# A change to a kernel

A Trainium2 kernel in raw Bass. Each change is traced through the code before it is run; then its result is given, and at the end why.

## The inputs

From the reference program:

~~~python
kernel_name = 'mk_adaln_d2_jaxref_r8_752cd1'
~~~

The reference program's inputs, by name, type and shape:

~~~text
L0_attn_x: float32 [4, 256, 256]
L0_attn_Wq: float32 [256, 2048]
L0_attn_Wk: float32 [256, 2048]
L0_attn_Wv: float32 [256, 2048]
L0_attn_Wz: float32 [256, 2048]
L0_attn_Wa: float32 [256, 16]
L0_attn_Wb: float32 [256, 16]
L0_attn_conv_q_w: float32 [2048, 4]
L0_attn_conv_k_w: float32 [2048, 4]
L0_attn_conv_v_w: float32 [2048, 4]
L0_attn_norm_w: float32 [2048]
L0_attn_Wout: float32 [2048, 256]
L0_ffn_lut: float32 [16]
L0_ffn_gate_idx: int32 [688, 256]
L0_ffn_up_idx: int32 [688, 256]
L0_ffn_down_idx: int32 [256, 688]
L0_c: float32 [4, 256]
L0_wmod: float32 [256, 1536]
L1_attn_wq_codes: float32 [256, 2048]
L1_attn_wq_scales: float32 [8, 2048]
L1_attn_bq: float32 [2048]
L1_attn_wk_codes: float32 [256, 2048]
L1_attn_wk_scales: float32 [8, 2048]
L1_attn_bk: float32 [2048]
L1_attn_wv_codes: float32 [256, 2048]
L1_attn_wv_scales: float32 [8, 2048]
L1_attn_bv: float32 [2048]
L1_attn_wo_codes: float32 [2048, 256]
L1_attn_wo_scales: float32 [64, 256]
L1_attn_bo: float32 [256]
L1_ffn_norm_w: float32 [256]
L1_ffn_gate_w: float32 [32, 256]
L1_ffn_w13: float32 [32, 256, 256]
L1_ffn_w2: float32 [32, 128, 256]
L1_ffn_shared_gate_w: float32 [256, 128]
L1_ffn_shared_up_w: float32 [256, 128]
L1_ffn_shared_down_w: float32 [128, 256]
L1_c: float32 [4, 256]
L1_wmod: float32 [256, 1536]
~~~

## The kernel

This version passes the check below. Parts that the changes do not touch are left out, as marked.

~~~python
from contextlib import ExitStack
import concourse.bass as bass
from concourse import mybir
ALU = mybir.AluOpType
ACT = mybir.ActivationFunctionType
AX = mybir.AxisListType
F32 = mybir.dt.float32
F32R = mybir.dt.float32r
I32 = mybir.dt.int32
U32 = mybir.dt.uint32
P = 128
B, S, D = 4, 256, 256
T = B * S
KC = D // P
NT = T // P
H, HD, TAPS = 16, 128, 4
PAD = TAPS - 1
BAND = T + B * PAD
INTER, LUT = 688, 16
MT = -(-INTER // P)
# ... lines 21 to 28 stand in the diff
SLOTS = E * CAP
NOWHERE = 1 << 20
RING, WRING = 6, 4
HALF = CAP // 2
QKV = 3 * KC * P
EW = 3 * D
SCALE = float(HD) ** -0.5
# ... lines 36 to 39 left out
M_CW, M_NW, M_WBA, M_BQKV, M_BO, M_RMS, M_GW = 0, 192, 208, 272, 320, 322, 324
# ... lines 41 to 46 left out
def build(nc, a, out, b_rows, code_rows):
    ctx = ExitStack()
    slot_rows = nc.dram_tensor("slot_rows", (SLOTS, ROW), F32, kind="Internal").ap()
    out_rows = nc.dram_tensor("out_rows", (T * TOPK, D), F32, kind="Internal").ap()
    named = {}
    def sg(name):
        name = REUSED.get(name, name)
        if name not in named:
            named[name] = ctx.enter_context(nc.semaphore(name))
        return named[name]
# ... lines 57 to 63 left out
    def at(name, n):
        return sg(name), n + (H if name in REUSED else 0)
    def rows_back(t):
        if t < RING:
            return sg(f"moe_xb{t}"), 16 * (-(-(E - t) // RING) + 1)
        return sg(f"moe_w{t - RING}"), 16 * (E // WRING + 1)
    def sb(name, cols, dt=F32):
        return ctx.enter_context(nc.sbuf_tensor(name, [P, cols], dt))[:, :]
# ... lines 72 to 75 left out
    with ctx:
        psum = ctx.enter_context(nc.psum_tensor("psum", [P, 8 * 512], F32))[:, :]
        def bank(i, n=512):
            return psum[:, i * 512:i * 512 + n]
        x_t, h_t = sb("x_t", KC * T), sb("h_t", KC * T)
# ... lines 81 to 86 stand in the diff
        iota_e, tok_id = cst[:, C_IOTA:C_IOTA + E], cst[:, C_TOK:C_TOK + NT]
        small = sb("small", 680)
        used = [0]
        def few(n):
            v = small[:, used[0]:used[0] + n]
            used[0] += n
            assert used[0] <= 640
            return v
        mod = [few(6 * KC * B), few(6 * KC * B)]
        msgn, mabs = few(6 * KC * B), few(6 * KC * B)
        stat, rstd, neg_half = few(NT), few(NT), few(2 * NT)
        ct = [few(KC * B), few(KC * B)]
        a_tok, a_head = few(H * NT), few(NT)
        ssq_s, rqk0, rqk1 = few(2 * NT), few(2 * NT), few(2 * NT)
# ... lines 101 to 109 stand in the diff
            o, v = base, []
            for n in sizes:
                v.append(of[:, o:o + n])
                o += n
            assert o <= ARENA, o
# ... lines 115 to 134 stand in the diff
        p0, p1 = carve(512, 512, base=10 * T)
        pt_h, pt_l = carve(4 * 512, 4 * 512, base=11 * T, of=arena_r)
        code, scl, w10, w11 = carve(QKV, QKV, QKV, QKV, base=15 * T)
        wqh0, wqh1, wql0, wql1 = carve(QK, QK, QK, QK, base=15 * T + 4 * QKV, of=arena_r)
        (wo_c,) = carve(H * D, base=15 * T + 4 * QKV + 4 * QK)
# ... lines 140 to 143 left out
        (xr, we0, we1, we2, we3) = carve(KC * T, EW, EW, EW, EW, base=5 * T)
        we = [we0, we1, we2, we3]
        moe_tiles = carve(*[2 * ROW] * RING, *[2 * CAP] * 2, *[CAP] * 4, *[2 * D] * RING, T, D, base=10 * T)
# ... lines 147 to 154 stand in the diff
            for n in sizes:
                v.append(G[:, o:o + n])
                o += n
# ... lines 158 to 163 stand in the diff
            return v.rearrange("p (b s) -> p b s", b=B)
        def by_tile(v, n=P):
# ... lines 166 to 170 left out
        def modv(l, w, k, b):
            c = (w * KC + k) * B + b
            return mod[l][:, c:c + 1]
        SA, CA, GA, SB_, CB, GB = range(6)
# ... lines 175 to 185 left out
        def var_pe(pe, tag):
# ... lines 187 to 191 left out
            i.then_inc(norm(tag, "rows")[0], 1)
            pe.wait_ge(*norm(tag, "rows_sb"))
# ... lines 194 to 200 left out
        def square_act(act, tag, src, ready):
            for k in range(KC):
                act.wait_ge(*norm(*ready, k))
                nc.scalar.activation(chunk(ln_sq, k), chunk(src, k), ACT.Square).then_inc(norm(tag, "sq")[0], 1)
# ... lines 205 to 209 left out
        def stat_dve(dve, tag, eps):
            dve.wait_ge(*norm(tag, "rows"))
            nc.vector.tensor_copy(ln_b[0:2 * NT, 0:P], bank(2)[0:2 * NT, 0:P]).then_inc(norm(tag, "rows_sb")[0], 1)
            dve.wait_ge(*norm(tag, "var"))
            nc.vector.tensor_scalar(stat, bank(3)[:, 0:NT], 1.0 / D, eps, ALU.mult, ALU.add).then_inc(norm(tag, "stat")[0], 1)
# ... lines 215 to 242 left out
        def residual_dve(dve, done, l, w, y, k):
            for b in range(B):
# ... lines 245 to 255 stand in the diff
            return psum[:, 4 * 512 + i * P:4 * 512 + i * P + P]
        def s_seam(b):
            return psum[:, 4 * 512 + T + b * PAD:4 * 512 + T + b * PAD + PAD]
        def turns0(eng, turn):
# ... lines 260 to 273 left out
        def since(h, n):
            return not isinstance(h, int) or h >= n
# ... lines 276 to 278 left out
        def _(sp):
            sp.dma_start(ct[0], a["c0"]).then_inc(sg("in_c"), 16)
            sp.dma_start(ct[1], a["c1"]).then_inc(sg("in_c"), 16)
            sp.dma_start(x_t, a["x"]).then_inc(sg("in_x"), 16)
            sp.dma_start(cst, a["cst"]).then_inc(sg("in_cst"), 16)
            sp.dma_start(wmod[0], a["wmod0"]).then_inc(sg("in_wmod0"), 16)
# ... lines 285 to 300 stand in the diff
                sp.dma_start(gate[:, 0:T], b_rows[bass.ds(h, 1), :].broadcast_to([P, T])).then_inc(sg("a0_b"), 16)
                for s in "qk":
                    if since(h, 1):
# ... lines 304 to 306 left out
                    sp.dma_start(sw[s][64:128, :], c_[s][0:64, :]).then_inc(sg("a0_sw_" + s), 16)
# ... lines 308 to 318 stand in the diff
                             nil.unsqueeze(1).broadcast_to([P, T * TOPK // (H * P), D])).then_inc(sg("moe_fill"), 16)
# ... lines 320 to 324 left out
                turn(2 * i + 1, i, 1, True)
# ... lines 326 to 337 stand in the diff
                for g in range(4):
# ... lines 339 to 349 left out
            for e in range(WRING):
                sp.dma_start(we[e], a["w_moe"][e]).then_inc(sg(f"moe_w{e}"), 16)
            sp.wait_ge(sg("attn_out"), 2 * KC)
            sp.dma_start(wsh, a["w_moe"][E]).then_inc(sg("moe_wsh"), 16)
            def load_rows(e):
                sp.dma_start(xb[e % RING].rearrange("p (r c) -> p r c", c=ROW),
                             slot_rows[e * CAP:(e + 1) * CAP, :].rearrange("(r p) c -> p r c", p=P))\
                    .then_inc(sg(f"moe_xb{e % RING}"), 16)
# ... lines 358 to 374 stand in the diff
                sp.wait_ge(*at(f"moe_sc{r}", 32 * (-(-(E - r) // RING))))
            sp.dma_start(over[0:E, :], code_rows[0:E, 0:D]).then_inc(sg("in_over"), 16)
            for t in range(NT):
# ... lines 378 to 387 stand in the diff
                pe.wait_ge(sg("silu_c"), 2)
                pe.wait_ge(sg(f"in_wmod{l}"), 16)
                for f in range(6 * KC):
                    for k in range(KC):
                        i = nc.tensor.matmul(bank(6 + l)[:, f * B:f * B + B],
# ... lines 393 to 425 left out
            def turn(h, hh, par, st):
                def w(j, k):
                    return wh[par][:, (j * KC + k) * P:(j * KC + k) * P + P]
                if 1 in st:
                    pe.wait_ge(sg(f"a0_w{par}"), 16 * (hh + 1))
# ... lines 431 to 434 left out
                    project(slot(0), lambda k: w(0, k), P).then_inc(sg("a0_q"), 1)
# ... lines 436 to 441 left out
                if 3 in st:
# ... lines 443 to 446 left out
                    t.then_inc(sg("a0_gT"), 1)
                if 1 in st:
# ... lines 449 to 453 left out
                    project(slot(1), lambda k: w(1, k), P).then_inc(sg("a0_k"), 1)
                    pe.wait_ge(sg("a0_silu_q"), h + 1)
                    project(slot(0), lambda k: w(2, k), P).then_inc(sg("a0_v"), 1)
                if 2 in st:
                    pe.wait_ge(sg("a0_rope_q"), h)
                    pe.wait_ge(sg("a0_rope_k"), h)
                    if since(h, 2):
                        pe.wait_ge(sg("a0_gT_sb"), h - 1)
# ... lines 462 to 491 left out
                if 2 in st:
# ... lines 493 to 495 left out
                    for i in range(NT):
                        o = slot(1)[:, i * P:i * P + P]
                        m = nc.tensor.matmul(o, A[:, i * P:i * P + P], v_tok[:, i * P:i * P + P], start=True, stop=(i % 2 == 0),
                                             skip_group_check=True)
# ... lines 500 to 506 left out
            pe.wait_ge(sg("a0_gT_sb"), H)
# ... lines 508 to 516 left out
                        between()
# ... lines 518 to 527 stand in the diff
                for o in range(KC):
                    for n in range(2):
                        i = nc.tensor.matmul(bank(4 + 2 * o + n), lut_w[0:r, 2 * UPC + m * D + o * P:2 * UPC + m * D + o * P + P],
                                             hsb[m % 2][0:r, n * 512:n * 512 + 512], start=(m == 0), stop=(m == MT - 1))
                    i.then_inc(sg("f_down"), 1)
            for m in range(MT):
# ... lines 534 to 536 left out
                project(slot(0), lambda k: lut_w[:, k * INTER + m * P:k * INTER + m * P + r], r).then_inc(sg("f_g"), 1)
# ... lines 538 to 553 left out
            def turn1(h, hh, par, st):
# ... lines 555 to 581 left out
                if 1 in st:
# ... lines 583 to 585 left out
                    project_by_halves(slot(0), par, 0).then_inc(sg("a1_q"), 1)
# ... lines 587 to 591 left out
                if 1 in st:
# ... lines 593 to 596 left out
                    project_by_halves(slot(1), par, 1).then_inc(sg("a1_k"), 1)
# ... lines 598 to 663 left out
            def turn_rows(e):
                pe.wait_ge(*at(f"moe_xb{e % RING}", 16 * (e // RING + 1)))
# ... lines 666 to 671 left out
                i.then_inc(sg("moe_T"), 1)
            def up_e(e):
                pe.wait_ge(*at(f"moe_w{e % WRING}", 16 * (e // WRING + 1)))
# ... lines 675 to 683 left out
            def down_e(e):
                pe.wait_ge(*at("moe_act", e + 1))
                if e >= 2:
                    pe.wait_ge(*at(f"moe_eo_{e % 2}", e // 2))
# ... lines 688 to 690 left out
                i.then_inc(sg("moe_down"), 1)
# ... lines 692 to 696 left out
            for e in range(E):
                if e + 2 < E:
                    turn_rows(e + 2)
                if e + 1 < E:
# ... lines 701 to 717 stand in the diff
            for l in range(2):
                nc.scalar.activation(ct[l], ct[l], ACT.Silu).then_inc(sg("silu_c"), 1)
            square_act(act, "n0", ln_c, ("n0", "centred"))
            act.wait_ge(sg("ba_ps"), 1)
            nc.scalar.activation(ba_sb, psum[0:2 * H, 4 * 512:4 * 512 + T], ACT.Copy).then_inc(sg("ba_sb"), 1)
            def turn(h, hh, par, st):
# ... lines 724 to 746 left out
                if 3 in st:
                    act.wait_ge(sg("a0_gT"), h - 1)
                    nc.scalar.activation(G[:, bass.ds((h - 2) * T, T)], psum[:, 4 * 512:4 * 512 + T], ACT.Copy,
                                         scale=par_in[:, bass.ds(M_NW + h - 2, 1)]).then_inc(sg("a0_gT_sb"), 1)
                if 1 in st:
# ... lines 752 to 759 left out
                    if since(h, 2):
                        act.wait_ge(sg("a0_gT"), h - 1)
                    nc.scalar.activation(sz[par], slot(1), ACT.Silu).then_inc(sg("a0_silu_z"), 1)
                    act.wait_ge(sg("a0_ab"), h + 1)
                    nc.scalar.activation(gate, gate, ACT.Tanh, scale=0.5).then_inc(sg("a0_tanh"), 1)
                if 2 in st:
# ... lines 766 to 769 left out
                    for i in range(NT):
                        c = slice(i * P, i * P + P)
                        m = nc.scalar.activation(v_tok[:, c], slot(0)[:, c], ACT.Copy,
                                                 scale=rqk[1 - par][:, NT + i:NT + i + 1])
# ... lines 774 to 777 left out
                    for i in range(NT):
# ... lines 779 to 781 left out
                        m = nc.scalar.activation(junk[:, i * P:i * P + P], slot(1)[:, i * P:i * P + P], ACT.Square, scale=rqk[1 - par][:, i:i + 1],
# ... lines 783 to 788 stand in the diff
            for m in range(MT):
# ... lines 790 to 793 left out
                nc.scalar.activation(gsb[0:r, :], slot(0)[0:r, :], ACT.Silu).then_inc(sg("f_silu"), 1)
            square_act(act, "n2", ln_c, ("n2", "centred"))
            def turn1(h, hh, par, st):
                old = 1 - par
                def expo(b):
# ... lines 799 to 804 left out
                    for i in range(2):
                        e = nc.scalar.activation(prob[b % 2][:, i * S:i * S + S], bank(4 + b % 2)[:, i * S:i * S + S], ACT.Exp,
                                                 bias=nmax[:, 2 * b + i:2 * b + i + 1], scale=SCALE,
# ... lines 808 to 834 left out
                if 1 in st:
                    act.wait_ge(sg("a1_v"), h + 1)
                    nc.scalar.activation(v_h[par], slot(0), ACT.Copy).then_inc(sg("a1_hi"), 1)
            for k in range(KC):
                act.wait_ge(*norm("n2", "out", k))
                nc.scalar.activation(chunk(hh_h, k), chunk(h_t, k), ACT.Copy).then_inc(sg("in_hi"), 1)
# ... lines 841 to 844 left out
            nc.scalar.activation(ex, lg, ACT.Exp).then_inc(sg("moe_exp"), 1)
# ... lines 846 to 850 left out
            nc.scalar.activation(sgs, slot(0), ACT.Silu).then_inc(sg("moe_sh_silu"), 1)
            act.wait_ge(*at("moe_wov_ps", 1))
            nc.scalar.activation(wov_t[0:E, :], psum[0:E, 6 * 512:6 * 512 + T], ACT.Copy).then_inc(sg("moe_wov_sb"), 1)
            def rows_e(e):
                act.wait_ge(*at("moe_T", e + 1))
# ... lines 856 to 865 left out
            for e in range(E):
# ... lines 867 to 870 left out
                if e % 2:
                    act.wait_ge(*at("moe_down", e + 1))
                    if e >= RING:
                        act.wait_ge(*at(f"moe_over{e % 2}", 16 * ((e - RING) // 2 + 1)))
                        act.wait_ge(*at(f"moe_sc{e % RING}", 32 * (e // RING)))
                    nc.scalar.activation(eo[e % RING], bank(7), ACT.Copy).then_inc(sg("moe_eo_1"), 1)
        @block.vector
        def _(dve):
            def modulation(l):
                dve.wait_ge(sg("mod_ps"), l + 1)
                n = KC * B
                done = sg("mod")
                nc.vector.tensor_copy(mod[l], bank(6 + l)[:, 0:6 * n]).then_inc(done, 1)
                dve.wait_ge(done, 4 * l + 1)
# ... lines 885 to 890 left out
                i.then_inc(done, 1)
                dve.wait_ge(done, 4 * l + 2)
# ... lines 893 to 895 left out
                i.then_inc(done, 1)
                dve.wait_ge(done, 4 * l + 3)
# ... lines 898 to 900 left out
                i.then_inc(done, 1)
                dve.wait_ge(done, 4 * l + 4)
            dve.wait_ge(sg("in_x"), 16)
            dve.wait_ge(sg("in_cst"), 16)
            centre_dve(dve, "n0")
# ... lines 906 to 916 stand in the diff
            nc.vector.tensor_copy(a_tok.rearrange("p (h i) -> p h i", i=NT),
# ... lines 918 to 920 left out
            def turn(h, hh, par, st):
                def conv(w, s, dst):
                    dve.wait_ge(sg("a0_tap_" + s), h + 1)
                    for j in range(1, TAPS):
                        if j > 1:
                            dve.wait_ge(sg("a0_conv_" + s), 3 * h + j - 1)
                        nc.vector.scalar_tensor_tensor(by_batch(dst), by_batch(u[s])[:, :, j:j + S],
                                                       par_in[:, bass.ds(M_CW + (w * H + h) * TAPS + j, 1)],
                                                       by_batch(dst), ALU.mult, ALU.add).then_inc(sg("a0_conv_" + s), 1)
# ... lines 930 to 944 stand in the diff
                    dve.wait_ge(sg("a0_tanh"), h)
                    nc.vector.scalar_tensor_tensor(by_tile(gm[:, 0:T]), by_tile(gate[:, 0:T]), 1.0, over_tiles(mask, NT),
                                                   ALU.add, ALU.mult)
                    nc.vector.scalar_tensor_tensor(seams(gm), seams(gate), 1.0, over_tiles(seam, B), ALU.add, ALU.mult)\
# ... lines 949 to 951 left out
                if 2 in st:
                    dve.wait_ge(sg("a0_ssqT"), h)
                    if since(h, 2):
# ... lines 955 to 961 stand in the diff
                    dve.wait_ge(sg("a0_gm"), h)
                    if since(h, 2):
                        dve.wait_ge(sg("a0_o"), h - 1)
                    nc.vector.tensor_tensor(A, psum[:, 4 * 512:4 * 512 + BAND], gm, ALU.mult).then_inc(sg("a0_A"), 1)
# ... lines 966 to 972 stand in the diff
                    nc.vector.tensor_copy(rows_sb[0:2 * NT, :], bank(7)[0:2 * NT, 0:P]).then_inc(sg("a0_rows_sb"), 1)
# ... lines 974 to 989 left out
            nc.vector.tensor_reduce(stat, ss_all.rearrange("p (h i) -> p i h", i=NT), AX.X, ALU.add).then_inc(sg("rms_sum"), 1)
# ... lines 991 to 1005 stand in the diff
                    dve.wait_ge(sg("rms_sb"), 1)
                nc.vector.tensor_tensor(chunk(ln_c, k), slot(k), rb, ALU.mult).then_inc(sg("y"), 1)
                dve.wait_ge(sg("y"), k + 1)
                residual_dve(dve, "x_new", 0, GA, ln_c, k)
            dve.wait_ge(sg("x_new"), KC)
            layer_norm_dve(dve, "n1", 0, SB_, CB)
            for m in range(MT):
# ... lines 1013 to 1017 left out
                nc.vector.tensor_tensor(hsb[m % 2][0:r, :], slot(1)[0:r, :], gsb[0:r, :], ALU.mult).then_inc(sg("f_h"), 1)
# ... lines 1019 to 1027 left out
            def turn1(h, hh, par, st):
                old = 1 - par
                def peak(b):
# ... lines 1031 to 1033 left out
                    nc.vector.tensor_reduce(m, by_tile(bank(4 + b % 2), S), AX.X, ALU.max).then_inc(sg("a1_max"), 1)
# ... lines 1035 to 1079 left out
                if 2 in st:
                    dve.wait_ge(sg("a1_o"), h)
                    nc.vector.tensor_scalar(G[:, bass.ds((h - 1) * T, T)], slot(1), par_in[:, bass.ds(M_BQKV + 2 * H + h - 1, 1)],
                                            None, ALU.add).then_inc(sg("a1_o_sb"), 1)
# ... lines 1084 to 1100 left out
            def done(ins):
# ... lines 1102 to 1104 left out
            v3 = {"lg": by_tile(lg, E), "ex": by_tile(ex, E), "mk": by_tile(mk, E), "rank": by_tile(rank, E),
                  "val": by_tile(val, E)}
# ... lines 1107 to 1115 left out
            nc.vector.tensor_tensor(v3["lg"], by_tile(bank(4, NT * E), E), over_cols(mx, E), ALU.subtract)\
                .then_inc(sg("moe_shifted"), 1)
            dve.wait_ge(*at("moe_exp", 1))
            done(nc.vector.tensor_reduce(sm, v3["ex"], AX.X, ALU.add))
            done(nc.vector.reciprocal(sm, sm))
            done(nc.vector.tensor_tensor(v3["ex"], v3["ex"], over_cols(sm, E), ALU.mult))
# ... lines 1122 to 1131 left out
            nc.vector.tensor_reduce(v3["mk"], eq4.rearrange("p j t e -> p t e j"), AX.X, ALU.add).then_inc(sg("moe_mask"), 1)
# ... lines 1133 to 1135 left out
            done(nc.vector.tensor_reduce(v3["rank"], prod4.rearrange("p j t e -> p t e j"), AX.X, ALU.add))
            nc.vector.tensor_tensor(by_tile(xt.bitcast(I32), ROW)[:, :, D:ROW], v3["rank"], over_cols(tok4, E), ALU.add)\
# ... lines 1138 to 1143 left out
            done(nc.vector.tensor_tensor(v3["ex"], v3["ex"], over_cols(sm, E), ALU.mult))
            dve.wait_ge(*at("moe_count", 1))
            count = bank(5, NT * E)
            done(nc.vector.tensor_tensor(v3["val"], by_tile(count, E), far[:, 0:E].unsqueeze(1).broadcast_to([P, NT, E]), ALU.add))
# ... lines 1148 to 1151 left out
            nc.vector.tensor_copy(slot_i.bitcast(I32), slot_f).then_inc(sg("moe_slot"), 1)
            nc.vector.scalar_tensor_tensor(far, count, float(CAP), ex, ALU.is_ge, ALU.mult).then_inc(sg("moe_wov"), 1)
            dve.wait_ge(*at("moe_sh_up", 2))
            dve.wait_ge(*at("moe_sh_silu", 1))
            nc.vector.tensor_tensor(aas, slot(1), sgs, ALU.mult).then_inc(sg("moe_sh_act"), 1)
# ... lines 1157 to 1162 stand in the diff
                    dve.wait_ge(*at("moe_up_1", e - 1))
                nc.vector.tensor_copy(xT[1], bank(1)).then_inc(sg("moe_xT_1"), 1)
            def act_e(e):
                dve.wait_ge(*at("moe_up_1", e + 1))
                dve.wait_ge(*at("moe_silu", e + 1))
                if e >= 2:
# ... lines 1169 to 1177 stand in the diff
                    act_e(e + 1)
                if e % 2 == 0:
                    dve.wait_ge(*at("moe_down", e + 1))
                    if e >= RING:
# ... lines 1182 to 1201 stand in the diff
            nc.gpsimd.memset(nil, 0.0)
# ... lines 1203 to 1214 stand in the diff
            i = nc.gpsimd.memset(rows_sb, 0.0)
            i.then_inc(sg("pool_set"), 1)
            pool.wait_ge(sg("a_sb"), 1)
            pool.wait_ge(sg("in_cst"), 16)
            def turn(h, hh, par, st):
                def blocks(t):
# ... lines 1221 to 1239 stand in the diff
                    nc.gpsimd.tensor_tensor(seams(gate), by_batch(gate[:, 0:T])[:, :, P:P + PAD],
                                            over_cols(a_head.rearrange("p (b j) -> p b j", j=2)[:, :, 0], PAD),
                                            ALU.mult).then_inc(sg("a0_ab_seam"), 1)
                    pool.wait_ge(sg("a0_ab_seam"), h + 1)
                    nc.gpsimd.tensor_tensor(blocks(gate), blocks(gate), over_cols(a_head, P), ALU.mult).then_inc(sg("a0_ab"), 1)
# ... lines 1245 to 1250 left out
                if 1 in st:
                    for j, s in enumerate("qk"):
                        pool.wait_ge(sg("a0_conv_" + s), 3 * h + 3)
                        if since(h, 1):
                            pool.wait_ge(sg("a0_S"), h)
                        nc.gpsimd.tensor_tensor(by_batch(rot[s]), by_batch(c_[s]), over_tiles(cos_t, B), ALU.mult)\
                            .then_inc(sg("a0_rc_" + s), 1)
# ... lines 1258 to 1269 stand in the diff
                if since(h, 2):
# ... lines 1271 to 1292 left out
            for t in range(NT):
                pool.wait_ge(*at("moe_xt", t // 2 + 1))
                for j in range(TOPK):
                    nc.gpsimd.indirect_dma_start(
# ... lines 1297 to 1307 stand in the diff
    import numpy as np
    import concourse.bacc as _bacc
    from concourse.bass_utils import run_bass_kernel_spmd as _run
    x = {k: np.asarray(v) for k, v in inputs.items()}
    def rows(w):
# ... lines 1313 to 1329 left out
    idx = np.zeros((P, LUTC), np.int32)
# ... lines 1331 to 1367 left out
    code_rows = nc.dram_tensor("code_rows", (NE, T), F32, kind="Internal").ap()
# ... lines 1369 to 1372 left out
~~~

## The check

Each version is built for the chip and then run in the instruction-level simulator with its race detector on. The run must end, and the outputs must be finite and agree with the reference within bounds. A version can fail by a data race, a semaphore race, a deadlock, NaN or inf, wrong values, a read of memory that it has not written, or a refusal by the build. The simulator fills memory that was never written with NaN and refuses most reads of bytes that still belong to an earlier tile.

## Change 1, to the kernel above

~~~diff
--- before.py
+++ after.py
@@ -21,8 +21,10 @@
 UPC = KC * INTER
 LUTC = 2 * UPC + MT * D
 LW = LUTC // H
-LTURN = LUT // 2
 LPRE, LPOST = 2 * LW, 6 * LW
+LC = 336
+LCH = -(-LUTC // LC)
+PAIRS = LUT // 2
 E, TOPK, CAP = 32, 4, 256
 NE = E + 1
 ROW = D + E
@@ -81,6 +83,7 @@
         cst, par_in = sb("cst", C_ALL), sb("par_in", M_ALL)
         lut_w, lut_w_r = twice("lut_w", LUTC)
         nowhere, nil = sb("nowhere", ROW), sb("nil", D)
+        lut_idx = lut_w.bitcast(I32)
         ident, ones, inv_d = cst[:, C_ID:C_ID + P], cst[:, C_ONE:C_ONE + P], cst[:, C_INV:C_INV + P]
         strict, mask, seam = cst[:, C_STRICT:C_STRICT + P], cst[:, C_MASK:C_MASK + P], cst[:, C_SEAM:C_SEAM + PAD]
         cos_t, sin_t = cst[:, C_COS:C_COS + S], cst[:, C_SIN:C_SIN + S]
@@ -101,9 +104,9 @@
         rqk = [rqk0, rqk1]
         ss_all = few(H * NT)
         nmax, rsum, rinv = few(8), few(8), few(8)
-        lut = few(LUT)
+        lut, lut_step = few(LUT), few(PAIRS)
         tok4 = few(NT)
-        ARENA = 25408
+        ARENA = 24832
         arena, arena_r = twice("arena", ARENA)
         G, halves = twice("G", H * T)
         def carve(*sizes, base=0, of=arena):
@@ -115,20 +118,18 @@
             return v
         UW = B * (S + PAD)
         (uq, uk, uv, cq, ck, cv0, cv1, swq, swk, qr, kr, sqq, sqk, sz0, sz1, gate, gm, A, v_tok, junk,
-         wh0, wh1, lidx, lt_all, lacc, rows_sb) = carve(
+         rows_sb, wh0, wh1) = carve(
             UW, UW, UW, T, T, T, T, T, T, T, T, T, T, T, T, BAND, BAND, BAND, T, T,
-            4 * KC * P, 4 * KC * P, LW, LTURN * LW, LW, P)
+            P, 4 * KC * P, 4 * KC * P)
         u, c_ = {"q": uq, "k": uk, "v": uv}, {"q": cq, "k": ck}
         sw, rot, sqr = {"q": swq, "k": swk}, {"q": qr, "k": kr}, {"q": sqq, "k": sqk}
         cv, sz, wh = [cv0, cv1], [sz0, sz1], [wh0, wh1]
-        lt = [lt_all[:, j * LW:j * LW + LW] for j in range(LTURN)]
-        lidx_i = lidx.bitcast(I32)
         wmod = [G[:, 0:KC * 6 * D], G[:, KC * 6 * D:2 * KC * 6 * D]]
         ba_sb = G[0:2 * H, 2 * KC * 6 * D:2 * KC * 6 * D + T]
-        (pre_idx, pre_tmp) = carve(LPRE, LUT * LPRE, base=5 * T)
-        ln_c, ln_sq, ln_b, rb, gsb, hsb0, hsb1, post_idx, post_tmp = carve(KC * T, KC * T, T, T, T, T, T, LPOST, 4 * LPOST)
-        post = [post_tmp[:, j * LPOST:j * LPOST + LPOST] for j in range(4)]
-        (wout,) = carve(H * D, base=ARENA - P - (LTURN + 2) * LW - 8 * KC * P)
+        ln_c, ln_sq, ln_b, rb, gsb, hsb0, hsb1, lv0, lv1, lb0, lb1 = carve(
+            KC * T, KC * T, T, T, T, T, T, (PAIRS - 1) * LC, (PAIRS - 1) * LC, LC, LC)
+        lut_v, lut_b0 = [lv0, lv1], [lb0.bitcast(I32), lb1.bitcast(I32)]
+        (wout,) = carve(H * D, base=ARENA - 56 - H * D)
         hsb = [hsb0, hsb1]
         QK = 2 * KC * P
         (qh0, qh1, ql0, ql1, k_h, k_l, vh0, vh1, vl0, vl1) = carve(*[T] * 10, of=arena_r)
@@ -147,8 +148,8 @@
         xb, moe_tiles = moe_tiles[:RING], moe_tiles[RING:]
         xT, sgl, aa, eo = moe_tiles[0:2], moe_tiles[2:4], moe_tiles[4:6], moe_tiles[6:6 + RING]
         wov_t, over = moe_tiles[6 + RING:]
-        (eqall, prod, lg, ex, mk, rank, val, far, m8, mi, mif, slot_f, slot_i, w4, mx, sm) = carve(
-            TOPK * NT * E, TOPK * NT * E, *[NT * E] * 6, NT * 8, NT * 8, NT * 8, NT * TOPK, NT * TOPK, NT * TOPK, NT, NT,
+        (eqall, prod, lg, ex, mk, rank, val, far, m8, mi, mif, slot_f, slot_i, w4, place, mx, sm) = carve(
+            TOPK * NT * E, TOPK * NT * E, *[NT * E] * 6, NT * 8, NT * 8, NT * 8, NT * TOPK, NT * TOPK, NT * TOPK, 2 * E, NT, NT,
             base=10 * T + RING * 2 * ROW + 4 * CAP + 4 * CAP + RING * 2 * D + T + D)
         def carve_g(o, *sizes):
             v = []
@@ -158,6 +159,7 @@
             assert o <= H * T
             return v
         wsh, sgs, aas, y0, xt, o4 = carve_g(0, EW, T, T, KC * T, NT * ROW, NT * TOPK * D)
+        (diag2,) = carve_g(EW, 2 * T)
         def chunk(t, k):
             return t[:, k * T:(k + 1) * T]
         def by_batch(v):
@@ -245,11 +247,10 @@
                 c = slice(k * T + b * S, k * T + b * S + S)
                 i = nc.vector.scalar_tensor_tensor(x_t[:, c], y[:, c], modv(l, w, k, b), x_t[:, c], ALU.mult, ALU.add)
             i.then_inc(sg(done), 1)
-        def post_sum(eng, ops, j, done, c):
-            tail = lut_w[:, LUTC - LPOST:LUTC][:, c]
-            if j > 1:
-                eng.wait_ge(sg(done), j - 1)
-            ops.tensor_tensor(tail, post[0][:, c] if j == 1 else tail, post[j % 4][:, c], ALU.add).then_inc(sg(done), 1)
+        def lut_cols(c):
+            return c * LC, min(LC, LUTC - c * LC)
+        def lut_bit(k, n):
+            return psum[:, 6 * 512 + (k - 1) * LC:6 * 512 + (k - 1) * LC + n].bitcast(I32)
         def slot(i):
             return psum[:, i * T:i * T + T]
         def s_block(i):
@@ -285,16 +286,15 @@
             sp.dma_start(wmod[1], a["wmod1"]).then_inc(sg("in_wmod1"), 16)
             sp.dma_start(par_in, a["par_in"]).then_inc(sg("in_par"), 16)
             sp.dma_start(lut, a["lut"].broadcast_to([P, LUT])).then_inc(sg("in_lut"), 16)
-            sp.dma_start(pre_idx.bitcast(I32), a["idx_pre"]).then_inc(sg("in_idx"), 16)
-            sp.dma_start(lidx_i, a["idx"][0]).then_inc(sg("a0_idx"), 16)
             for par in range(2):
                 sp.dma_start(wh[par], a["w_qkvz"][par]).then_inc(sg(f"a0_w{par}"), 16)
+            sp.dma_start(lut_idx[:, 0:LPRE], a["idx_pre"]).then_inc(sg("in_idx"), 16)
+            sp.dma_start(lut_idx[:, LPRE:LUTC - LPOST].rearrange("p (h c) -> p h c", c=LW),
+                         a["idx"].rearrange("h p c -> p h c")).then_inc(sg("in_idx"), 16)
+            sp.dma_start(lut_idx[:, LUTC - LPOST:LUTC], a["idx_post"]).then_inc(sg("in_idx"), 16)
             sp.wait_ge(sg("ba_sb"), 1)
             sp.dma_start(b_rows, ba_sb[0:H, :]).then_inc(sg("b_rows"), 16)
             sp.wait_ge(sg("b_rows"), 16)
-            def lut_out(h, hh):
-                sp.wait_ge(sg("a0_lut_add"), LTURN * (h + 1))
-                sp.dma_start(lut_w[:, bass.ds(LPRE + hh * LW, LW)], lacc).then_inc(sg("a0_lut_out"), 16)
             def turn(h, hh, par, ahead):
                 if since(h, 1):
                     sp.wait_ge(sg("a0_gm"), h)
@@ -308,11 +308,6 @@
                 if ahead:
                     sp.wait_ge(sg("a0_z"), h + 1)
                     sp.dma_start(wh[par], a["w_qkvz"][h + 2]).then_inc(sg(f"a0_w{par}"), 16)
-                if par == 1:
-                    lut_out(h, hh)
-                    if ahead:
-                        sp.wait_ge(sg("a0_lut_tmp"), LTURN * (h + 1))
-                        sp.dma_start(lidx_i, a["idx"][hh + 1]).then_inc(sg("a0_idx"), 16)
                 sp.dma_start(slot_rows.rearrange("(h p r) c -> h p r c", h=H, p=P)[h],
                              nowhere.unsqueeze(1).broadcast_to([P, SLOTS // (H * P), ROW])).then_inc(sg("moe_fill"), 16)
                 sp.dma_start(out_rows.rearrange("(h p r) c -> h p r c", h=H, p=P)[h],
@@ -326,12 +321,8 @@
             turn(H - 2, H // 2 - 1, 0, False)
             turn(H - 1, H // 2 - 1, 1, False)
             sp.wait_ge(sg("a0_z"), H)
-            sp.wait_ge(sg("a0_lut_out"), 16 * (H // 2))
             sp.dma_start(wout, a["w_out"]).then_inc(sg("in_wout"), 16)
-            sp.wait_ge(sg("a0_gT_sb"), H)
-            sp.dma_start(post_idx.bitcast(I32), a["idx_post"]).then_inc(sg("in_idx"), 16)
-            sp.wait_ge(sg("lut_post_dve"), LUT - 1)
-            sp.wait_ge(sg("lut_post_pool"), LUT - 1)
+            sp.wait_ge(sg("lut_done"), LCH)
             sp.wait_ge(sg("attn_out"), KC)
             def load1(h):
                 sp.dma_start(code, a["qkv_codes"][h]).then_inc(sg("a1_code"), 16)
@@ -358,17 +349,19 @@
             sp.wait_ge(*at("moe_in", 16 * NT * TOPK))
             for e in range(RING):
                 load_rows(e)
-            for e in range(E):
-                sp.wait_ge(*at(f"moe_eo_{e % 2}", e // 2 + 1))
-                if e >= 2:
-                    sp.wait_ge(*at(f"moe_over{e % 2}", 16 * (e // 2)))
-                sp.dma_start(code_rows[e:e + 1, 0:D], eo[e % RING][P - 1:P, D:2 * D]).then_inc(sg(f"moe_over{e % 2}"), 16)
-                if e + WRING < E:
-                    sp.wait_ge(*at("moe_down", e + 1))
-                    sp.dma_start(we[e % WRING], a["w_moe"][e + WRING]).then_inc(sg(f"moe_w{e % WRING}"), 16)
-                if e >= 2 and e - 2 + RING < E:
-                    sp.wait_ge(*at(f"moe_sc{(e - 2) % RING}", 32 * ((e - 2) // RING + 1)))
-                    load_rows(e - 2 + RING)
+            for e in range(-2, E):
+                if 0 <= e + 2 < E - RING:
+                    sp.wait_ge(*at("moe_T", e + 3))
+                    sp.wait_ge(*at("moe_place", e + 3))
+                    load_rows(e + 2 + RING)
+                if e >= 0:
+                    if e + WRING < E:
+                        sp.wait_ge(*at("moe_down", e + 1))
+                        sp.dma_start(we[e % WRING], a["w_moe"][e + WRING]).then_inc(sg(f"moe_w{e % WRING}"), 16)
+                    if e >= 2:
+                        sp.wait_ge(*at(f"moe_over{e % 2}", 16 * (e // 2)))
+                    sp.wait_ge(*at(f"moe_eo_{e % 2}", e // 2 + 1))
+                    sp.dma_start(code_rows[e:e + 1, 0:D], eo[e % RING][P - 1:P, D:2 * D]).then_inc(sg(f"moe_over{e % 2}"), 16)
             for r in range(2):
                 sp.wait_ge(*at(f"moe_over{r}", 16 * (E // 2)))
             for r in range(RING):
@@ -378,10 +371,11 @@
                 sp.dma_start(o4[:, t * TOPK * D:(t + 1) * TOPK * D],
                              out_rows[t * P * TOPK:(t + 1) * P * TOPK, :].rearrange("(p j) c -> p (j c)", j=TOPK))\
                     .then_inc(rows_back(t)[0], 16)
-            for k in range(KC):
-                sp.wait_ge(sg("y_out"), k + 1)
-                sp.dma_start(out[:, k * T:(k + 1) * T], chunk(x_t, k)).then_inc(sg("out_written"), 16)
-            sp.wait_ge(sg("out_written"), 16 * KC)
+            for b in range(B):
+                sp.wait_ge(sg("y_out"), KC * (b + 1))
+                sp.dma_start(out.rearrange("p (k s) -> p k s", k=KC)[:, :, b * S:b * S + S],
+                             x_t.rearrange("p (k s) -> p k s", k=KC)[:, :, b * S:b * S + S]).then_inc(sg("out_written"), 16)
+            sp.wait_ge(sg("out_written"), 16 * B)
         @block.tensor
         def _(pe):
             def modulation(l):
@@ -518,10 +512,7 @@
             out_project(wout, lambda: spread_pe(pe, "r0"))
             layer_norm_pe(pe, "n1", 0)
             pe.wait_ge(*norm("n1", "out"))
-            pe.wait_ge(sg("lut_pre"), LUT - 1)
-            pe.wait_ge(sg("a0_lut_out"), 16 * (H // 2))
-            pe.wait_ge(sg("lut_post_dve"), LUT - 1)
-            pe.wait_ge(sg("lut_post_pool"), LUT - 1)
+            pe.wait_ge(sg("lut_done"), LCH)
             def down(m):
                 r = min(P, INTER - m * P)
                 pe.wait_ge(sg("f_h"), m + 1)
@@ -701,17 +692,23 @@
                     up_e(e + 1)
                 down_e(e)
             pe.wait_ge(sg("in_over"), 16)
+            pe.wait_ge(*at("moe_diag", 1))
             for m in range(KC):
                 for n in range(2):
                     nc.tensor.matmul(bank(2 * m + n), over[0:E, m * P:m * P + P], wov_t[0:E, n * 512:n * 512 + 512],
                                      start=True, stop=False, skip_group_check=True)
             for t in range(NT):
-                pe.wait_ge(*at("moe_sum", TOPK * (t + 1)))
-                for m in range(KC):
-                    i = nc.tensor.matmul(psum[:, m * T + t * P:m * T + t * P + P],
-                                         o4[:, t * TOPK * D + m * P:t * TOPK * D + m * P + P], ident,
-                                         start=False, stop=(t % 4 == 3), skip_group_check=True)
-            i.then_inc(sg("moe_routed"), 1)
+                pe.wait_ge(*rows_back(t))
+                for j in (2, 3, 0):
+                    if j == 0:
+                        pe.wait_ge(*at("moe_sum", 2 * (t + 1)))
+                    for m in range(KC):
+                        o = (t * TOPK + j) * D + m * P
+                        i = nc.tensor.matmul(psum[:, m * T + t * P:m * T + t * P + P], o4[:, o:o + P],
+                                             diag2[:, (2 * t + j - 2) * P:(2 * t + j - 1) * P] if j else ident,
+                                             start=False, stop=(j == 0), skip_group_check=True)
+                if t % 2:
+                    i.then_inc(sg("moe_routed"), 1)
         @block.scalar
         def _(act):
             act.wait_ge(sg("in_c"), 32)
@@ -783,6 +780,18 @@
                                                  accum_out=ss_all[:, bass.ds((h - 1) * NT + i, 1)])
                     m.then_inc(sg("a0_sqo"), 1)
             turns0(act, turn)
+            for c in range(LCH):
+                o, n = lut_cols(c)
+                act.wait_ge(sg("lut_b0"), c + 1)
+                if c >= 2:
+                    act.wait_ge(sg("lut_done"), c - 1)
+                for p in range(1, PAIRS):
+                    i = nc.scalar.activation(lut_v[c % 2][:, (p - 1) * LC:(p - 1) * LC + n], lut_b0[c % 2][:, 0:n], ACT.Identity,
+                                             bias=lut[:, 2 * p:2 * p + 1], scale=lut_step[:, p:p + 1])
+                i.then_inc(sg("lut_v"), 1)
+                act.wait_ge(sg("lut_bits"), c + 1)
+                nc.scalar.activation(lut_w[:, o:o + n], lut_b0[c % 2][:, 0:n], ACT.Identity, bias=lut[:, 0:1],
+                                     scale=lut_step[:, 0:1]).then_inc(sg("lut_v0"), 1)
             act.wait_ge(*norm("r0", "spread"))
             nc.scalar.activation(rb, psum[:, 4 * 512:4 * 512 + T], ACT.Copy).then_inc(sg("rms_sb"), 1)
             square_act(act, "n1", ln_c, ("n1", "centred"))
@@ -906,11 +915,6 @@
             modulation(0)
             stat_dve(dve, "n0", 1e-5)
             diag_dve(dve, "n0")
-            dve.wait_ge(sg("in_lut"), 16)
-            dve.wait_ge(sg("in_idx"), 16)
-            for j in range(LUT):
-                nc.vector.tensor_scalar(pre_tmp[:, j * LPRE:j * LPRE + LPRE], pre_idx.bitcast(I32), float(j), lut[:, j:j + 1],
-                                        ALU.is_equal, ALU.mult).then_inc(sg("lut_tmp"), 1)
             modulate_dve(dve, "n0", 0, SA, CA)
             modulation(1)
             dve.wait_ge(sg("ba_ps"), 2)
@@ -930,15 +934,6 @@
                 def rope(s):
                     dve.wait_ge(sg("a0_rs_" + s), h + 1)
                     nc.vector.tensor_tensor(rot[s], rot[s], sw[s], ALU.add).then_inc(sg("a0_rope_" + s), 1)
-                def look(js):
-                    for j in js:
-                        if j == 0 and par == 0:
-                            dve.wait_ge(sg("a0_idx"), 16 * (hh + 1))
-                        if j == 0 and since(h, 1):
-                            dve.wait_ge(sg("a0_lut_add"), LTURN * h)
-                        n = par * LTURN + j
-                        nc.vector.tensor_scalar(lt[j], lidx_i, float(n), lut[:, n:n + 1], ALU.is_equal, ALU.mult)\
-                            .then_inc(sg("a0_lut_tmp"), 1)
                 def seams(t):
                     return t[:, T:BAND].rearrange("p (b j) -> p b j", j=PAD)
                 if 2 in st:
@@ -955,7 +950,6 @@
                         dve.wait_ge(sg("a0_rqk"), h - 1)
                     nc.vector.tensor_scalar(ssq_s, bank(7)[:, P:P + 2 * NT], 1e-24, None, ALU.max).then_inc(sg("a0_ssq_s"), 1)
                 if 1 in st:
-                    look(range(0, LTURN // 2))
                     conv(1, "k", ck)
                 if 2 in st:
                     dve.wait_ge(sg("a0_S"), h)
@@ -966,7 +960,6 @@
                 if 1 in st:
                     conv(2, "v", cv[par])
                     rope("q")
-                    look(range(LTURN // 2, LTURN))
                     dve.wait_ge(sg("a0_ssq"), h + 1)
                     if since(h, 1):
                         dve.wait_ge(sg("a0_ssqT"), h)
@@ -991,15 +984,40 @@
             dve.wait_ge(sg("rms_sum"), 1)
             nc.vector.tensor_scalar(stat, stat, 1.0 / (H * HD), 1e-6, ALU.mult, ALU.add).then_inc(norm("r0", "stat")[0], 1)
             diag_dve(dve, "r0")
-            dve.wait_ge(sg("in_idx"), 32)
-            for j in range(LUT):
-                if j >= len(post):
-                    dve.wait_ge(sg("lut_post_pool"), max(1, j - len(post)))
-                nc.vector.tensor_scalar(post[j % 4], post_idx.bitcast(I32), float(j), lut[:, j:j + 1],
-                                        ALU.is_equal, ALU.mult).then_inc(sg("lut_tmp"), 1)
-                if j:
-                    dve.wait_ge(sg("lut_tmp"), LUT + j + 1)
-                    post_sum(dve, nc.vector, j, "lut_post_dve", slice(0, LPOST // 2))
+            dve.wait_ge(sg("in_lut"), 16)
+            dve.wait_ge(sg("in_idx"), 48)
+            lut2 = lut.rearrange("p (j i) -> p j i", i=2)
+            nc.vector.tensor_tensor(lut_step, lut2[:, :, 1], lut2[:, :, 0], ALU.subtract)
+            def low_bit(c):
+                o, n = lut_cols(c)
+                if c >= 2:
+                    dve.wait_ge(sg("lut_v0"), c - 1)
+                nc.vector.tensor_scalar(lut_b0[c % 2][:, 0:n], lut_idx[:, o:o + n], 1, None, ALU.bitwise_and)\
+                    .then_inc(sg("lut_b0"), 1)
+            dve.wait_ge(sg("a0_gT"), H)
+            low_bit(0)
+            for c in range(LCH):
+                o, n = lut_cols(c)
+                if c + 1 < LCH:
+                    low_bit(c + 1)
+                if c:
+                    dve.wait_ge(sg("lut_done"), c)
+                for k in range(1, 4):
+                    i = nc.vector.tensor_scalar(lut_bit(k, n), lut_idx[:, o:o + n], 1 << k, None, ALU.bitwise_and)
+                i.then_inc(sg("lut_bits"), 1)
+                dve.wait_ge(sg("lut_bits"), c + 1)
+                dve.wait_ge(sg("lut_v"), c + 1)
+                def v(p):
+                    return lut_v[c % 2][:, (p - 1) * LC:(p - 1) * LC + n] if p else lut_w[:, o:o + n]
+                for k in range(1, 4):
+                    for p in range(PAIRS - (1 << k), -1, -(1 << k)):
+                        if k == 1 and p == 0:
+                            dve.wait_ge(sg("lut_v0"), c + 1)
+                        i = nc.vector.copy_predicated(v(p), lut_bit(k, n), v(p + (1 << (k - 1))))
+                    if k < 3:
+                        i.then_inc(sg("lut_sel"), 1)
+                        dve.wait_ge(sg("lut_sel"), 2 * c + k)
+                i.then_inc(sg("lut_done"), 1)
             for k in range(KC):
                 dve.wait_ge(sg("attn_out"), k + 1)
                 if k == 0:
@@ -1157,6 +1175,10 @@
             for k in range(KC):
                 dve.wait_ge(*at("moe_sh_down", k + 1))
                 nc.vector.tensor_tensor(chunk(y0, k), slot(k), chunk(h_t, k), ALU.add).then_inc(sg("moe_y0"), 1)
+            def place_e(e):
+                dve.wait_ge(*at(f"moe_xb{e % RING}", 16 * (e // RING + 1)))
+                nc.vector.tensor_copy(place.bitcast(I32)[:, 2 * e:2 * e + 2],
+                                      xb[e % RING].bitcast(I32).rearrange("p (r c) -> p r c", c=ROW)[:, :, D + e]).then_inc(sg("moe_place"), 1)
             def rows_e(e):
                 dve.wait_ge(*at("moe_T", e + 1))
                 if e >= 2:
@@ -1169,9 +1191,13 @@
                     dve.wait_ge(*at("moe_down", e - 1))
                 nc.vector.tensor_tensor(aa[e % 2], bank(3 + 2 * (e % 2))[:, 0:CAP], sgl[e % 2], ALU.mult)\
                     .then_inc(sg("moe_act"), 1)
+            place_e(0)
             rows_e(1)
+            place_e(1)
             act_e(0)
             for e in range(E):
+                if e + 2 < E:
+                    place_e(e + 2)
                 if e % 2 and e + 2 < E:
                     rows_e(e + 2)
                 if e + 1 < E:
@@ -1182,20 +1208,32 @@
                         dve.wait_ge(*at(f"moe_over{e % 2}", 16 * ((e - RING) // 2 + 1)))
                         dve.wait_ge(*at(f"moe_sc{e % RING}", 32 * (e // RING)))
                     nc.vector.tensor_copy(eo[e % RING], bank(6)).then_inc(sg("moe_eo_0"), 1)
+            def last_e(b):
+                dve.wait_ge(*at("moe_routed", b + 1))
+                for k in range(KC):
+                    c = slice(k * T + b * S, k * T + b * S + S)
+                    nc.vector.tensor_tensor(ln_c[:, c], psum[:, c], y0[:, c], ALU.add).then_inc(sg("y"), 1)
+                for k in range(KC):
+                    c = slice(k * T + b * S, k * T + b * S + S)
+                    dve.wait_ge(sg("y"), 2 * KC + b * KC + k + 1)
+                    nc.vector.scalar_tensor_tensor(x_t[:, c], ln_c[:, c], modv(1, GB, k, b), x_t[:, c], ALU.mult, ALU.add)\
+                        .then_inc(sg("y_out"), 1)
+            for t in range(NT):
+                for j in range(2):
+                    i = nc.vector.tensor_scalar(diag2[:, (2 * t + j) * P:(2 * t + j + 1) * P], ident,
+                                                w4[:, t * TOPK + 2 + j:t * TOPK + 3 + j], None, ALU.mult)
+            i.then_inc(sg("moe_diag"), 1)
             for t in range(NT):
                 rows = o4[:, t * TOPK * D:(t + 1) * TOPK * D]
                 dve.wait_ge(*rows_back(t))
                 nc.vector.tensor_scalar(rows[:, 0:D], rows[:, 0:D], w4[:, t * TOPK:t * TOPK + 1], None, ALU.mult)\
                     .then_inc(sg("moe_sum"), 1)
-                for j in range(1, TOPK):
-                    dve.wait_ge(*at("moe_sum", TOPK * t + j))
-                    nc.vector.scalar_tensor_tensor(rows[:, 0:D], rows[:, j * D:(j + 1) * D], w4[:, t * TOPK + j:t * TOPK + j + 1],
-                                                   rows[:, 0:D], ALU.mult, ALU.add).then_inc(sg("moe_sum"), 1)
-            dve.wait_ge(*at("moe_routed", 1))
-            for k in range(KC):
-                nc.vector.tensor_tensor(chunk(ln_c, k), slot(k), chunk(y0, k), ALU.add).then_inc(sg("y"), 1)
-                dve.wait_ge(sg("y"), 2 * KC + k + 1)
-                residual_dve(dve, "y_out", 1, GB, ln_c, k)
+                dve.wait_ge(*at("moe_sum", 2 * t + 1))
+                nc.vector.scalar_tensor_tensor(rows[:, 0:D], rows[:, D:2 * D], w4[:, t * TOPK + 1:t * TOPK + 2],
+                                               rows[:, 0:D], ALU.mult, ALU.add).then_inc(sg("moe_sum"), 1)
+                if t % 2 and t > 1:
+                    last_e(t // 2 - 1)
+            last_e(B - 1)
         @block.gpsimd
         def _(pool):
             nc.gpsimd.memset(neg_half, -0.5).then_inc(sg("pool_set"), 1)
@@ -1203,12 +1241,6 @@
             nc.gpsimd.memset(nowhere.bitcast(I32), NOWHERE).then_inc(sg("pool_fill"), 1)
             pool.wait_ge(sg("pool_set"), 1)
             rstd_pool(pool, "n0")
-            for j in range(1, LUT):
-                pool.wait_ge(sg("lut_tmp"), j + 1)
-                if j > 1:
-                    pool.wait_ge(sg("lut_pre"), j - 1)
-                nc.gpsimd.tensor_tensor(lut_w[:, 0:LPRE], pre_tmp[:, 0:LPRE] if j == 1 else lut_w[:, 0:LPRE],
-                                        pre_tmp[:, j * LPRE:j * LPRE + LPRE], ALU.add).then_inc(sg("lut_pre"), 1)
             pool.wait_ge(*norm("n0", "out"))
             for s in "qkv":
                 nc.gpsimd.memset(by_batch(u[s])[:, :, 0:PAD], 0.0)
@@ -1221,19 +1253,9 @@
                     return by_tile(t[:, 0:T])
                 def seams(t):
                     return t[:, T:BAND].rearrange("p (b j) -> p b j", j=PAD)
-                def add(js):
-                    for j in js:
-                        if j == 0 and par == 0:
-                            continue
-                        pool.wait_ge(sg("a0_lut_tmp"), LTURN * h + j + 1)
-                        if j == 1 and par == 0:
-                            if since(h, 1):
-                                pool.wait_ge(sg("a0_lut_out"), 16 * hh)
-                            nc.gpsimd.tensor_tensor(lacc, lt[0], lt[1], ALU.add).then_inc(sg("a0_lut_add"), 2)
-                        else:
-                            pool.wait_ge(sg("a0_lut_add"), LTURN * h + j)
-                            nc.gpsimd.tensor_tensor(lacc, lacc, lt[j], ALU.add).then_inc(sg("a0_lut_add"), 1)
-                if 1 in st:
+                if 1 in st:
+                    if since(h, 1):
+                        pool.wait_ge(sg("a0_ab"), h)
                     nc.gpsimd.tensor_copy(a_head, a_tok[:, bass.ds(h * NT, NT)]).then_inc(sg("a0_a"), 1)
                     pool.wait_ge(sg("a0_a"), h + 1)
                     pool.wait_ge(sg("a0_b"), 16 * (h + 1))
@@ -1258,12 +1280,8 @@
                         pool.wait_ge(sg("a0_sw_" + s), 32 * (h + 1))
                         nc.gpsimd.tensor_tensor(by_batch(sw[s]), by_batch(sw[s]), over_tiles(sin_t, B), ALU.mult)\
                             .then_inc(sg("a0_rs_" + s), 1)
-                        add(range(j * LTURN // 2, (j + 1) * LTURN // 2))
             turns0(pool, turn)
             rstd_pool(pool, "r0")
-            for j in range(1, LUT):
-                pool.wait_ge(sg("lut_tmp"), LUT + j + 1)
-                post_sum(pool, nc.gpsimd, j, "lut_post_pool", slice(LPOST // 2, LPOST))
             rstd_pool(pool, "n1")
             def weights(h, par):
                 pool.wait_ge(sg("a1_code"), 80 * (h + 1))
@@ -1297,11 +1315,12 @@
                         slot_rows, bass.IndirectOffsetOnAxis(slot_i.bitcast(I32)[:, j * NT + t:j * NT + t + 1], 0),
                         xt[:, t * ROW:(t + 1) * ROW], None, bounds_check=SLOTS - 1, oob_is_err=False).then_inc(sg("moe_in"), 16)
             for e in range(E):
+                pool.wait_ge(*at("moe_place", e + 1))
                 pool.wait_ge(*at(f"moe_eo_{e % 2}", e // 2 + 1))
                 for r in range(2):
-                    c = r * ROW + D + e
+                    c = 2 * e + r
                     nc.gpsimd.indirect_dma_start(
-                        out_rows, bass.IndirectOffsetOnAxis(xb[e % RING].bitcast(I32)[:, c:c + 1], 0),
+                        out_rows, bass.IndirectOffsetOnAxis(place.bitcast(I32)[:, c:c + 1], 0),
                         eo[e % RING][:, r * D:(r + 1) * D], None, bounds_check=T * TOPK - 1, oob_is_err=False)\
                         .then_inc(sg(f"moe_sc{e % RING}"), 16)
 def kernel(**inputs):
~~~

### Trace

1. The hunks, in order.
- Constants: `LC = 336`, `LCH`, `PAIRS = 8`; `LTURN` is removed.
- `lut_idx` views `lut_w` as int32; `lut_step` is new in `small`.
- ARENA becomes 24832. The turn carve is reordered, `lut_v` and `lut_b0` are new, and `wout` moves.
- `place` (64 columns) and `diag2` (over `sgs`, `aas`) are new.
- `lut_cols` and `lut_bit` (PSUM from bank 6) are new.
- SP: index DMAs on `in_idx` (48), the old LUT traffic removed, the expert loop reordered, output stored per batch.
- PE: waits `lut_done`; the final sum uses `diag2` and increments `moe_routed` every second t.
- ACT: LUT pair values, on `lut_v` and `lut_v0`.
- DVE: bit select on `lut_b0`, `lut_bits`, `lut_sel`, `lut_done`; also `place_e`, `moe_diag` and `last_e`.
- Pool: table adds removed, an `a0_ab` wait added, scatter offsets taken from `place`.

2. Space. The turn carve is 3108 + 12288 + 3108 + 2048 = 20552, `rows_sb` to 20680, the two `wh` to 22728. `wout` starts at 24832-56-4096 = 20680, just past `rows_sb`, and ends at 24776. The norm carve with the LUT pieces is 9216 + 4704 + 672 = 14592. `wo_c` ends at 24576. The router carve starts at 20096, takes 3952 and ends at 24048. `small` counts to 608 of the asserted 640. `diag2` is 768..2816 in G. All fit.

3. Semaphore count. Eight names go (`a0_idx`, `a0_lut_tmp`, `a0_lut_add`, `a0_lut_out`, `lut_tmp`, `lut_pre`, `lut_post_dve`, `lut_post_pool`) and eight come. The total does not grow.

4. Index load. LUTC = 2752 + 1536 = 4288, LW = 268, LPRE = 536, LPOST = 1608; the middle is 2144 = 8*268. Three DMAs give 48, and DVE waits `in_idx` 48, a full total. Every byte of `lut_idx` is written before it is read.

5. LUT handshake, LCH = 13, last chunk 256 wide.
- c=0: DVE `low_bit(0)` gives `lut_b0`=1, `low_bit(1)` gives 2, then bits give `lut_bits`=1. ACT needs `lut_b0` 1, writes seven pairs (`lut_v`=1), waits `lut_bits` 1 and overwrites `lut_w` (`lut_v0`=1). DVE selects and gives `lut_done`=1.
- c=6: `low_bit(7)` waits `lut_v0` 6, given in chunk 5. ACT waits `lut_done` 5, so `lut_v[0]` is free.
- c=12: there is no `low_bit(13)`; `lut_done` reaches 13 = LCH. No cycle appears.
- Is `lut_w` overwritten while its indices are still read? `lut_bits` c+1 follows all three reads, and `low_bit(c)` came earlier on DVE. Closed.

6. LUT values. At k=1, p = 6,4,2,0 take v(p+1) on bit 1. At k=2, p = 4,0 take v(p+2) on bit 2. At k=3, p = 0 takes v(4) on bit 3. With bit 0 as the interpolation factor this is the 16-entry table. `lut_sel` waits 2c+1 and 2c+2 separate the dependent rounds, as the Trainium skill's VectorE page demands for a same-engine read of fresh data. Each copy reads one PSUM operand, the mask, and `lut_bit` writes 4-byte integers, legal in PSUM.

7. Do the LUT buffers cover something alive? `lut_v` and `lut_b0` lie over 9216..14592: `swk`, `qr`, `kr`, `sqq`, `sqk`, `sz0`. ACT's first write follows `lut_b0` 1, which follows `dve.wait_ge(sg("a0_gT"), H)`, the last head transpose. Banks 6 and 7 had served the seam and row statistics of the turns, finished by the same wait. The printed norm work stands in banks 2 to 5.

8. Pool neighbour. Without `add`, could `a_head` be overwritten while the previous `gate` product reads it? The added `pool.wait_ge(sg("a0_ab"), h)` closes it.

9. Expert loop. At e=-2, SP waits `moe_T` 1 and `moe_place` 1, then loads expert 6 into ring slot 0: both readers of expert 0 are finished and past their `moe_xb0` waits. At e=10 it waits 13 and 13 and loads 18. The last load is at e=23, expert 31. Scatter e waits `moe_place` e+1, and `place` has separate columns 2e, 2e+1. DVE's `place_e(e+2)` needs rows issued several SP iterations earlier, so no ring of waits forms.

10. `diag2`. DVE writes it over `aas` after having waited `moe_sh_down` for both k, so PE's reads are finished. PE waits `moe_diag` 1. The product o4.T @ diag scales each token column by w4 columns 2 and 3, and the j=0 slice waits `moe_sum` 2(t+1), i.e. w0 and w1 summed. Values agree.

11. The final PSUM traffic. PE writes `psum[:, m * T + t * P:...]`. For m=0, t=0..3 fill bank 0 and t=4..7 bank 1; for m=1 banks 2 and 3. `last_e(0)` waits `moe_routed` 1, given after t=1, and reads `psum[:, c]` with c = 0..256 and 1024..1280, the first halves of banks 0 and 2. Does anything keep PE out of those banks then? By hand:
- t=2 on PE writes columns 256..384 of bank 0; j=2,3 wait only for `rows_back(2)`.
- t=3 on DVE: the second operation raises `moe_sum` to 8, then `if t % 2 and t > 1` calls `last_e(0)`.
- t=3 on PE: `pe.wait_ge(*at("moe_sum", 8))`, then the j=0 matmul writes columns 384..512 of bank 0.
Both sides are released by the same increment. DVE's first add reads bank 0 while PE writes bank 0, all 128 partitions on both sides. `moe_routed` 2 is not awaited by `last_e(0)`, and PE waits nothing of `y` or `y_out`. The columns are disjoint, the bank is not. The Trainium skill's PSUM page states that a TensorE write and a VectorE read in one bank and quadrant raise a collision even at disjoint columns, and that guarding must go by bank.

12. Does it repeat? `last_e(1)` at t=5 reads the second half of bank 0 while PE is in bank 1: clean. `last_e(2)` at t=7 reads the first half of bank 1, and PE's t=7, j=0 matmul writes columns 896..1024 there, released by `moe_sum` 16. The same overlap returns. `last_e(3)` follows the last matmul. The replaced code waited for the whole sum before any read.

13. Weighing. LUT selection, ring reuse, space and output stores hold. The fault is the unordered sharing of banks 0 and 2, then 1 and 3, between PE writes and DVE reads, with both released by one increment, so overlap is expected on practically every schedule. The remaining doubt is whether the detector goes by bank or by bytes. The forecast is a race, as a PSUM bank conflict.

Verdict before the run: it fails with a data race (chance of passing: 32 in 100).

### Result

The version failed with a data race.

~~~text
PsumBankConflict: PSUM bank conflict (core 0): DVE READ(psum) and the earlier PE WRITE(psum) both use PSUM bank 0, partitions 0-31, and nothing orders them: the earlier instruction is PE instruction #3802 and engine DVE is only synchronized with PE instructions through #3793.
Prior Instruction I-2590 :  PE Matmult out=[dt.float32@psum_set+384:[[4096, 128], [1, 128]]] in=[dt.float32@G_set+1664:[[16384, 128], [1, 128]], dt.float32@G_set+11008:[[16384, 128], [1, 128]]] start_tensor_calc=False stop_tensor_calc=False tile_size=(128, 128) tile_position=(0, 0) 
Current Instruction I-5116 : DVE TensorTensor wait:S[moe_routed]>=1 out=[dt.float32@arena_set:[[24832, 128], [1, 256]]] in=[dt.float32@psum_set:[[4096, 128], [1, 256]], dt.float32@G_set+2816:[[16384, 128], [1, 256]]] op=AluOpType.add  update:S[y]++1
~~~

## Trying a fix

Step 11 found it. In the message, `psum_set+384`, `G_set+1664` and `G_set+11008` decode to t=3, m=0, j=3, ahead of the j=0 product traced there. `last_e` needs a whole-bank wait: `moe_routed` 2 for batches 0 and 1, 4 for 2 and 3, also covering step 12.

~~~diff
--- before.py
+++ after.py
@@ -1210,5 +1210,5 @@
                     nc.vector.tensor_copy(eo[e % RING], bank(6)).then_inc(sg("moe_eo_0"), 1)
             def last_e(b):
-                dve.wait_ge(*at("moe_routed", b + 1))
+                dve.wait_ge(*at("moe_routed", 2 * (b // 2) + 2))
                 for k in range(KC):
                     c = slice(k * T + b * S, k * T + b * S + S)
~~~

After `moe_routed` 2 PE writes only banks 1 and 3 while batches 0 and 1 read banks 0 and 2; after 4 it writes nothing. No cycle forms: `last_e(0)` follows `moe_sum` 8 and `last_e(2)` follows 16, all that PE still needs from DVE. No space or increment count changes. The remaining risk is a fault after the old stop, in the last sums, the stores per batch or the values, none seen in the printed lines. Chance of passing: 87 in 100.

The patched version passed the check.

The run confirms that `last_e` in whole-bank steps clears the conflict and that the values hold; the patched version was not run on a chip. It cures the fault for both bank pairs, though a run stops at its first fault, so the `last_e(2)` part was never reported. Given up: batch 0's read beside t=2 and 3, batch 2's beside t=6 and 7. A PE wait on `y` before t=2 and t=6 is another place.

## Why change 1 failed

The PSUM skill page keeps engines apart by bank × quadrant, so a read must be ordered against every PE write to its bank in a quadrant that it reads, disjoint columns included. On a chip the harm comes if the accesses overlap: the page measured PSUM_COLLISION and wrong reads even at disjoint columns (this kernel not run there). The kernel before the change read only after the whole sum.

The trace in hindsight. Step 11 decided it, with the right banks, reader and missing order.

Its "Both sides are released by the same increment" holds for the j=0 matmul, not for the pair reported: the t=3, j=3 matmul waits `rows_back(3)` and needs no `moe_sum` 8. Step 13 repeats this in "both released by one increment", so its "practically every schedule" rests on too narrow a pair.

Step 7 lists "`swk`, `qr`, `kr`, `sqq`, `sqk`, `sz0`" for 9216..14592. `sz0` ends at 14372, so `lb1` also covers 220 columns of `sz1`; the same `a0_gT` wait guards it.

The doubt whether "the detector goes by bank or by bytes" is settled: by bank and partitions, as the message names them.

To carry over. When one late PSUM read is split into reads that start while PE still accumulates, list for each read the PE writes not yet awaited, and compare banks and 32-partition quadrants rather than columns.
